# A change to a kernel

A Trainium2 kernel in raw Bass. Each change is traced through the code before it is run; then its result is given, and at the end why.

## The inputs

From the reference program:

~~~python
kernel_name = 'mk_sandwich_d1_jaxref_r8_4fcaf9'
~~~

The reference program's inputs, by name, type and shape:

~~~text
L0_attn_x: float32 [32, 256, 128]
L0_attn_in_proj_w: float32 [128, 512]
L0_attn_conv_w: float32 [256, 1, 3]
L0_attn_conv_b: float32 [256]
L0_attn_x_proj_w: float32 [256, 288]
L0_attn_dt_proj_w: float32 [256, 256]
L0_attn_dt_proj_b: float32 [256]
L0_attn_out_proj_w: float32 [256, 128]
L0_attn_A_log: float32 [256, 16]
L0_attn_D_param: float32 [256]
L0_ffn_gate_w: float32 [16, 128]
L0_ffn_Wg: float32 [16, 256, 128]
L0_ffn_Wu: float32 [16, 256, 128]
L0_ffn_Wd: float32 [16, 128, 256]
L0_ffn_Ws_g: float32 [256, 128]
L0_ffn_Ws_u: float32 [256, 128]
L0_ffn_Ws_d: float32 [128, 256]
~~~

## The kernel

This version passes the check below. Parts that the changes do not touch are left out, as marked.

~~~python
from contextlib import ExitStack
import numpy as np
import concourse.bass as bass
from concourse import mybir
F32 = mybir.dt.float32
BF16 = mybir.dt.bfloat16
ALU = mybir.AluOpType
ACT = mybir.ActivationFunctionType
AX = mybir.AxisListType
P = 128
# ... lines 11 to 16 stand in the diff
    TILES = TOK // P
    DI = a["w_z"].shape[1]
    H2 = DI // P
    NG = DI // 64
    NSP = 8
    PAIRS = B // 2
    N = 2 * S
    CH = N // P
    STEPS = H2 * 4
    ITEMS = 2 * STEPS
# ... lines 27 to 33 stand in the diff
        def sem(name, ctx=top):
            return ctx.enter_context(nc.semaphore(name))
        X = sb("X", [P, TILES, DM])
        ident = sb("ident", [P, P])
        stats = sb("stats", [P, TILES, 6])
        mv = sb("mv", [P, TILES, 2])
        lnv = sb("lnv", [P, TILES])
        rstd = sb("rstd", [P, TILES])
# ... lines 42 to 56 stand in the diff
            return ctx.enter_context(nc.sbuf_tensor(name, shape, dt))
        def sem(name):
            return ctx.enter_context(nc.semaphore(name))
        w_z = sb("w_z", [P, DI])
# ... lines 61 to 85 stand in the diff
        w_xdT = dup[:, 1, 1, 0, 0, :].rearrange("p (k n) -> p k n", k=2)
        w_dt = dup[:, 1, 1, 0, 1, :].rearrange("p (k n) -> p k n", k=2)
# ... lines 88 to 95 stand in the diff
        SMALL = 16 * len(small)
        x_in = [sem(f"x_in{i}") for i in range(4)]
        w_loaded = sem("w_loaded")
        conv_loaded = sem("conv_loaded")
        id_zero = sem("id_zero")
        id_ready = sem("id_ready")
# ... lines 102 to 104 left out
        decay_ready = sem("decay_ready")
        wc_ready = sem("wc_ready")
        skip_ready = sem("skip_ready")
        wp_ready = sem("wp_ready")
        wd_ready = sem("wd_ready")
        stats_ready = sem("stats_ready")
        mv_ready = sem("mv_ready")
        ln_ready = sem("ln_ready")
        rstd_ready = sem("rstd_ready")
# ... lines 114 to 125 stand in the diff
        mp_free = sem("mp_free")
# ... lines 127 to 143 stand in the diff
        BEFORE = (CONV0, CONV1, DELTA0, DELTA1, BC, Z0, Z1)
        before = BEFORE.index
        def place(n, stage):
            if is_at(n, 0):
                return 9 + stage - (stage > OUT)
            if is_at(n, PAIRS - 1):
                return 8 * n + 6
            return 8 * n + 8 + stage
        def over_pairs(eng, body):
            body(0, 0, 0, True, False)
            with eng.Fori(0, (PAIRS - 4) // 2) as j:
                body(2 * j + 1, 1, j, False, False)
                body(2 * j + 2, 0, j + 1, False, False)
            for n in range(PAIRS - 3, PAIRS):
# ... lines 158 to 167 stand in the diff
                if not (isinstance(no, int) and no == 0):
                    pe.wait_ge(mp_free, no)
                u = uz[:, 1 - par, 2:4, :]
                if stage in (CONV0, CONV1):
                    h = stage - CONV0
                    for tap in range(3):
                        last = nc.tensor.matmul(mp[:].rearrange("p (b t) -> p b t", b=2),
                                                w_conv[:, tap, h * P:(h + 1) * P],
                                                xhT[:, bass.ds(2 * m, 2), tap:tap + S], start=(tap == 0), stop=(tap == 2))
                elif stage in (Z0, Z1):
                    h = stage - Z0
                    last = nc.tensor.matmul(mp[:].rearrange("p (b t) -> p b t", b=2),
                                            w_z[:, h * P:(h + 1) * P],
                                            xhT[:, bass.ds(2 * m, 2), 1:S + 1], start=True, stop=True)
                elif stage in (DELTA0, DELTA1):
                    h = stage - DELTA0
                    pe.wait_ge(silu_done, m + 1)
                    for c in range(2):
                        last = nc.tensor.matmul(mp[:], w_delta[:, c, h * P:(h + 1) * P], u[:, c, :],
# ... lines 187 to 193 stand in the diff
                pe.wait_ge(gate_done, 2 * m + 2)
                for c in range(CH):
                    for h in range(H2):
                        last = nc.tensor.matmul(mp[:, c * DM:(c + 1) * DM], uz[:, par, h, c * P:(c + 1) * P],
                                                w_out[:, h, :], start=(h == 0), stop=(h == 1))
                last.then_inc(mp_ready, 1)
# ... lines 200 to 214 stand in the diff
                    if n >= 4:
                        pe.wait_ge(tp_free, n - 3)
                    for c in range(CH):
                        last = nc.tensor.transpose(tp[:, n % 4, c * P:(c + 1) * P], xh[:, n % 4, c, :], ident[:])
                    last.then_inc(tp_ready, 1)
            pe.wait_ge(id_ready, 1)
# ... lines 221 to 224 left out
            pe.wait_ge(tp_free, 1)
            project(CONV0, 0, 0, before(CONV0))
            project(CONV1, 0, 0, before(CONV1))
            for c in range(2):
                for r in range(2):
                    last = nc.tensor.matmul(wp[:, c, 0:DI], w_xdT[:, r, c * P:(c + 1) * P], w_dt[:, r, :],
                                            start=(r == 0), stop=(r == 1))
            last.then_inc(wp_ready, 1)
            pe.wait_ge(wd_ready, 1)
# ... lines 234 to 239 stand in the diff
            project(Z1, 0, 0, before(Z1))
            turn(3)
# ... lines 242 to 259 stand in the diff
                        sums(n, par, s - 1)
                    no = place(n, s)
                    if s == OUT:
                        if not first:
                            output(n - 1, 1 - par, no)
                    elif s in (CONV0, CONV1):
                        if not is_at(n, PAIRS - 2, PAIRS - 1):
                            project(s, n + 2, par, no)
                    elif not last:
# ... lines 269 to 296 stand in the diff
                    h = stage - CONV0
                    last = nc.scalar.activation(uz[:, 1 - par, 2 + h, :], mp[:], ACT.Identity, bias=conv_b[:, h:h + 1])
                elif stage in (Z0, Z1):
# ... lines 300 to 335 stand in the diff
                act.wait_ge(ln_ready, part + 1)
                nc.scalar.activation(rstd[:, t0:t1], lnv[:, t0:t1], ACT.Exp, scale=-0.5).then_inc(rstd_ready, 1)
            def turned(q):
                for n in range(QP * q, QP * q + QP):
                    act.wait_ge(tp_ready, n + 1)
                    nc.scalar.activation(xhT[:, 2 * n:2 * n + 2, 1:S + 1], tp[:, n % 4, :].rearrange("p (b t) -> p b t", b=2),
                                         ACT.Copy).then_inc(tp_free, 1)
            for tile, name in small:
                act.dma_start(tile, a[name]).then_inc(w_loaded, 16)
            act.dma_start(conv_rows, a["conv_w"].unsqueeze(0).broadcast_to([P, 3, DI])).then_inc(conv_loaded, 16)
            act.wait_ge(eps_ready, 1)
            inverse(0, 0, QT)
            act.wait_ge(decay_ready, 1)
            nc.scalar.activation(decay[:], decay[:], ACT.Exp).then_inc(exp_ready, 1)
# ... lines 350 to 353 left out
            act.wait_ge(mp_free, 2)
            nc.scalar.activation(uz[:, 1, 2:4, :], uz[:, 1, 2:4, :], ACT.Silu).then_inc(silu_done, 1)
            act.wait_ge(wp_ready, 1)
            nc.scalar.activation(w_delta[:], wp[:, :, 0:DI], ACT.Copy).then_inc(wd_ready, 1)
            nc.scalar.preload_act_table_set(LOG_EXP)
# ... lines 359 to 383 stand in the diff
                            act.wait_ge(mp_free, 8 * n + 6)
                            nc.scalar.activation(uz[:, par, 0:2, :], uz[:, par, 0:2, :], ACT.Silu).then_inc(silu_done, 1)
                        else:
                            evacuate(CONV1, n + 1, 1 - par, 8 if first else 8 * n + 7)
                            act.wait_ge(mp_free, 9 if first else 8 * n + 8)
                            nc.scalar.activation(uz[:, par, :, :], uz[:, par, :, :], ACT.Silu).then_inc(silu_done, 1)
                        nc.scalar.preload_act_table_set(LOG_EXP)
                    elif s == OUT + 1:
                        if not first:
                            evacuate(OUT, n - 1, 1 - par, no)
                    elif s == CONV0 + 1:
                        if not is_at(n, PAIRS - 2, PAIRS - 1):
                            evacuate(CONV0, n + 2, par, no)
# ... lines 397 to 440 stand in the diff
                    if i in (0, 8):
                        pool.wait_ge(dup_in[par][h], 64 * uses + 64)
                    if i == 0:
                        pool.wait_ge(b_in[par], 32 * uses + 32)
                    if i % 2 == 0 and not (first and i < RING):
                        pool.wait_ge(sum_done, STEPS * n + (i - RING) // 2 + 1)
# ... lines 447 to 473 stand in the diff
                    dve.wait_ge(silu_done, n + 2)
                nc.vector.tensor_tensor(uz[:, par, h, :], yp[:], uz[:, par, h, :], ALU.mult).then_inc(gate_done, 1)
            def statistics(t0, t1):
                for t in range(t0, t1):
                    nc.vector.bn_stats(stats[:, t, :], X[:, t, :]).then_inc(stats_ready, 1)
                for t in range(t0, t1):
                    dve.wait_ge(stats_ready, t + 1)
                    nc.vector.bn_aggr(mv[:, t, :], stats[:, t, :]).then_inc(mv_ready, 1)
            def norm(q):
                for n in range(QP * q, QP * q + QP):
                    if n >= 4:
                        dve.wait_ge(tp_ready, n - 3)
                    for c in range(CH):
                        t = CH * n + c
                        nc.vector.tensor_scalar(xh[:, n % 4, c, :], X[:, t, :], mv[:, t, 0:1], rstd[:, t:t + 1],
                                                ALU.subtract, ALU.mult).then_inc(xh_ready, 1)
            nc.vector.memset(eps[:], EPS).then_inc(eps_ready, 1)
# ... lines 491 to 503 stand in the diff
            dve.wait_ge(exp_ready, 1)
            nc.vector.tensor_scalar(decay[:], decay[:], -1.0, None, ALU.mult).then_inc(decay_ready, 1)
            for i in range(1, 4):
                dve.wait_ge(x_in[i], 16)
# ... lines 508 to 576 stand in the diff
                spread(2 * j + 2, 0, j + 1)
                spread(2 * j + 3, 1, j + 1)
# ... lines 579 to 585 stand in the diff
    FH = F // P
    PAIRS, N, CH = B // 2, 2 * S, 2 * S // P
    GB = P // E
    GROUPS = B // GB
    SLOTS = E * CAP
    EG = SLOTS // P
    Y = O
    with ExitStack() as ctx:
        def sb(name, shape, dt=F32, c=ctx):
            return c.enter_context(nc.sbuf_tensor(name, shape, dt))
        def ps(name, shape, c):
            return c.enter_context(nc.psum_tensor(name, shape, F32))
        def sems(c, *names):
            return [c.enter_context(nc.semaphore(n)) for n in names]
# ... lines 600 to 616 left out
        with ExitStack() as c:
# ... lines 618 to 630 left out
            tp, lp, yp = ps("tp3", [P, N], c), ps("lp3", [P, N], c), ps("yp3", [P, N], c)
# ... lines 632 to 644 left out
            soft, exp_done, sc_ready, turned_s, found, taken, spread, expanded, w_expanded, sl_ready, sl_out = sems(
# ... lines 646 to 649 left out
            so_ready, mo_ready, lo_ready, ro_ready, on_ready = sems(c, "so_ready", "mo_ready", "lo_ready", "ro_ready", "on_ready")
            sx_ready, mx_ready, lx_ready, rx_ready, x_ready = sems(c, "sx_ready", "mx_ready", "lx_ready", "rx_ready", "x_ready")
# ... lines 652 to 662 left out
            def _(sp):
                for tile, name in ((gate_wT, "gate_wT"), (wsgT, "wsgT"), (wsuT, "wsuT"), (wsdT, "wsdT")):
                    sp.dma_start(tile[:], a[name]).then_inc(wf_loaded, 16)
            @block.gpsimd
            def _(pool):
                nc.gpsimd.memset(mask_e[:], 0.0).then_inc(ones_set, 1)
                nc.gpsimd.memset(mask_b[:], 1.0).then_inc(ones_set, 1)
                nc.gpsimd.iota(i_t[:], pattern=[[1, S]], base=0, channel_multiplier=0).then_inc(iota_ready, 1)
                nc.gpsimd.iota(i_p[:], pattern=[[P, 2]], base=0, channel_multiplier=1).then_inc(iota_ready, 1)
                pool.wait_ge(ones_set, 2)
                nc.gpsimd.affine_select(out=mask_b[:], in_=mask_b[:], compare_op=ALU.is_ge, fill=0.0, base=0,
                                        pattern=[[-E, GB]], channel_multiplier=1).then_inc(masks_ready, 1)
                pool.wait_ge(masks_ready, 1)
                nc.gpsimd.affine_select(out=mask_b[:], in_=mask_b[:], compare_op=ALU.is_ge, fill=0.0, base=E - 1,
                                        pattern=[[E, GB]], channel_multiplier=-1).then_inc(masks_ready, 1)
                for n in range(GB):
                    if n:
# ... lines 680 to 689 stand in the diff
                                            best[:, g].unsqueeze(1).broadcast_to([P, E, CAP]), ALU.mult).then_inc(w_expanded, 1)
            @block.scalar
            def _(act):
                def inverse(g, mvt, r, l, ready, l_ready, r_ready):
                    act.wait_ge(ready, 2 * g + 2)
                    nc.scalar.activation(lno[:, l, bass.ds(g * GT, GT)], mvt[:, bass.ds(g * GT, GT), 1], ACT.Ln,
                                         scale=1.0 / P, bias=eps[:, 0:1]).then_inc(l_ready, 1)
                    act.wait_ge(l_ready, g + 1)
                    nc.scalar.activation(r[:, bass.ds(g * GT, GT)], lno[:, l, bass.ds(g * GT, GT)], ACT.Exp,
                                         scale=-0.5).then_inc(r_ready, 1)
# ... lines 700 to 938 left out
        XG = sb("XG", [P, E, B, CAP])
# ... lines 940 to 957 left out
def is_at(n, *values):
    return isinstance(n, int) and n in values
def gather(nc, XG, normed, idx_x, pick_b, col_t, load_weights, k):
    E, B, CAP = XG.shape[1:]
    SLOTS, GB, DM = E * CAP, pick_b.shape[1], k["DM"]
    with ExitStack() as c:
        def sb(name, shape, dt=F32):
            return c.enter_context(nc.sbuf_tensor(name, shape, dt))
# ... lines 966 to 970 left out
        xp = c.enter_context(nc.psum_tensor("xp", [P, 2, SLOTS], F32))
# ... lines 972 to 1022 left out
            def middle(n, par):
                act.wait_ge(rest_ready, n + 1)
                if not is_at(n, 0, 1):
                    act.wait_ge(xp_ready, n - 1)
                nc.scalar.activation(x_lo[:, par:par + 1, 0], xt[:, bass.ds(n, 1)], ACT.Copy).then_inc(mid_ready, 1)
# ... lines 1028 to 1066 left out
            def low(n, par):
                pool.wait_ge(mid_ready, n + 1)
                nc.gpsimd.tensor_tensor(x_lo[:, par:par + 1, 1], xt[:, bass.ds(n, 1)], x_lo[:, par:par + 1, 0], ALU.subtract
                                        ).then_inc(low_ready, 1)
# ... lines 1071 to 1082 left out
def run_experts(nc, XG, XO, first_out, weights, w_in, load_weights):
    E, B, CAP = XG.shape[1:]
    wg, wu, wd = weights
    FH = wd.shape[2]
    CB = B // 2
    M = CB * CAP
    DM = wd.shape[3]
    BT = P // CAP
    EP = P // CAP
    with ExitStack() as c:
        def sb(name, shape):
            return c.enter_context(nc.sbuf_tensor(name, shape, F32))
# ... lines 1095 to 1097 left out
        dp = c.enter_context(nc.psum_tensor("dpx", [P, 2, M], F32))
# ... lines 1099 to 1182 left out
def scatter(nc, X, Y, made, row_t, slot_i, slot_w, eps, out_v, k):
    S, DM, TILES = k["S"], k["DM"], k["TILES"]
    B, EG = k["B"], len(made)
# ... lines 1186 to 1188 left out
    DE = EG // 2
    AE = EG - DE
    slot_ib, slot_wb = (v[:].rearrange("p e g b -> p e (g b)") for v in (slot_i, slot_w))
    with ExitStack() as c:
        def sb(name, shape):
            return c.enter_context(nc.sbuf_tensor(name, shape, F32))
# ... lines 1195 to 1198 left out
        mean, lnv, rstd, shift = [sb(n, [P, TILES]) for n in ("mean5", "lnv5", "rstd5", "shift5")]
        yp = c.enter_context(nc.psum_tensor("yss", [P, 2, 512], F32))
# ... lines 1201 to 1248 left out
        def _(dve):
            def places(n, par):
                if not is_at(n, 0, 1):
                    dve.wait_ge(yp_ready, n - 1)
                for e in range(DE):
                    ins = nc.vector.tensor_scalar(put[:, par, e, :], row_t[:], slot_ib[:, e, bass.ds(n, 1)],
# ... lines 1255 to 1287 left out
            def add(g):
# ... lines 1289 to 1325 left out
def lay_out(inputs):
    i = {n.removeprefix("L0_"): np.asarray(v) for n, v in inputs.items()}
    DI, E, F, D = i["attn_out_proj_w"].shape[0], *i["ffn_Wg"].shape
    def rows(w):
        return np.ascontiguousarray(w.reshape(-1, P, w.shape[1]).transpose(1, 0, 2))
    wx = i["attn_x_proj_w"]
    bc = np.concatenate([wx[:, DI + 16:DI + 32], wx[:, DI:DI + 16]], 1)
    return {
        "x": np.ascontiguousarray(i["attn_x"]),
        "w_u": np.ascontiguousarray(i["attn_in_proj_w"][:, 0:DI]),
        "w_z": np.ascontiguousarray(i["attn_in_proj_w"][:, DI:]),
        "conv_w": np.ascontiguousarray(i["attn_conv_w"][:, 0, :].T),
# ... lines 1338 to 1344 stand in the diff
        "dskip": np.ascontiguousarray(i["attn_D_param"].reshape(-1, P).T),
        "gate_wT": np.ascontiguousarray(i["ffn_gate_w"].T),
        "wgT": np.ascontiguousarray(i["ffn_Wg"].transpose(2, 0, 1)),
        "wuT": np.ascontiguousarray(i["ffn_Wu"].transpose(2, 0, 1)),
        "wdT": np.ascontiguousarray(i["ffn_Wd"].reshape(E, D, F // P, P).transpose(3, 0, 2, 1)),
# ... lines 1350 to 1353 left out
~~~

## The check

Each version is built for the chip and then run in the instruction-level simulator with its race detector on. The run must end, and the outputs must be finite and agree with the reference within bounds. A version can fail by a data race, a semaphore race, a deadlock, NaN or inf, wrong values, a read of memory that it has not written, or a refusal by the build. The simulator fills memory that was never written with NaN and refuses most reads of bytes that still belong to an earlier tile.

## Change 1, to the kernel above

~~~diff
--- before.py
+++ after.py
@@ -11,6 +11,7 @@
 EPS = 1e-5
 LOG = "natural_log"
 LOG_EXP = "natural_log_exp_and_others"
+FAR = 3e38
 def build(nc, a, out):
     B, S, DM = a["x"].shape
     TOK = B * S
@@ -27,7 +28,7 @@
     SPI = 2
     x_v = a["x"].rearrange("b (c p) d -> p (b c) d", p=P)
     out_v = out.rearrange("b (c p) d -> p (b c) d", p=P)
-    b_rows = nc.dram_tensor("b_rows", (2, 16, N), F32, kind="Internal").ap()
+    bc_rows = nc.dram_tensor("bc_rows", (2, 32, N), F32, kind="Internal").ap()
     with ExitStack() as top:
         def sb(name, shape, dt=F32, ctx=top):
             return ctx.enter_context(nc.sbuf_tensor(name, shape, dt))
@@ -42,15 +43,17 @@
         eps = sb("eps", [P, 1])
         xhT = sb("xhT", [P, B, S + 2])
         O = xhT[:, :, 0:S].rearrange("p b (c d) -> p b c d", d=DM)
-        mamba(nc, a, X, xhT, O, ident, stats, mv, lnv, rstd, eps, x_v, b_rows,
+        x_back = [sem(f"x_back{i}") for i in range(2)]
+        mamba(nc, a, X, xhT, O, ident, stats, mv, lnv, rstd, eps, x_v, bc_rows, x_back,
               dict(B=B, S=S, DM=DM, TILES=TILES, DI=DI, H2=H2, NG=NG, NSP=NSP, PAIRS=PAIRS, N=N,
                    CH=CH, STEPS=STEPS, ITEMS=ITEMS, SPI=SPI))
-        experts(nc, a, X, O, xhT, ident, eps, out_v, dict(B=B, S=S, DM=DM, TILES=TILES))
-def mamba(nc, a, X, xhT, O, ident, stats, mv, lnv, rstd, eps, x_v, b_rows, k):
+        experts(nc, a, X, O, xhT, ident, eps, out_v, x_back, dict(B=B, S=S, DM=DM, TILES=TILES))
+def mamba(nc, a, X, xhT, O, ident, stats, mv, lnv, rstd, eps, x_v, bc_rows, x_back, k):
     B, S, DM, TILES, DI, H2, NG = (k[n] for n in ("B", "S", "DM", "TILES", "DI", "H2", "NG"))
     NSP, PAIRS, N, CH, STEPS, ITEMS, SPI = (
         k[n] for n in ("NSP", "PAIRS", "N", "CH", "STEPS", "ITEMS", "SPI"))
     RING = 8
+    LAG = 4
     SP1 = S + 2
     with ExitStack() as ctx:
         def sb(name, shape, dt=F32):
@@ -61,25 +64,25 @@
         w_conv = sb("w_conv", [P, 3, DI])
         conv_b = sb("conv_b", [P, H2])
         w_delta = sb("w_delta", [P, 2, DI])
-        w_bc = sb("w_bc", [P, 2, P])
+        w_bc = sb("w_bc", [P, 2, 32])
         dt_b = sb("dt_b", [P, H2])
         w_out = sb("w_out", [P, 2, DM])
         decay = sb("decay", [P, NG * NSP])
         dskip = sb("dskip", [P, H2])
+        neg_ident = sb("neg_ident", [P, P])
         skip_diag = sb("skip_diag", [P, H2, P])
         fold = sb("fold", [P, 64])
-        pick = sb("pick", [P, NSP, P], BF16)
         uz = sb("uz", [P, 2, 4, N])
         dd = sb("dd", [P, 2, H2, N])
-        relux, absx = dd[:, 0], dd[:, 1]
-        onep = sb("onep", [P, H2, N])
+        delta, absx = dd[:, 0], dd[:, 1]
+        relux = sb("relux", [P, H2, N])
+        logx = sb("logx", [P, H2, N])
         dup = sb("dup", [P, 2, 2, H2, 2, N])
-        bcf = sb("bcf", [P, N])
-        c3 = sb("c3", [P, 2, N], BF16)
+        bcf = sb("bcf", [32, N])
         b_dup = sb("b_dup", [P, 2, NSP, N])
+        c_dup = X[:].rearrange("p (k t) d -> p k (t d)", k=2).rearrange("p k (s n) -> p k s n", s=NSP)
         states = sb("states", [P, RING, SPI, N])
-        da = ctx.enter_context(nc.psum_tensor("da", [P, 2, SPI, N], F32))
-        cb = ctx.enter_context(nc.psum_tensor("cb", [P, SPI, N], F32))
+        da = ctx.enter_context(nc.psum_tensor("da", [P, 3, SPI, N], F32))
         yp = ctx.enter_context(nc.psum_tensor("yp", [P, N], F32))
         mp = ctx.enter_context(nc.psum_tensor("mp", [P, N], F32))
         xh = dup[:, 1, 0].rearrange("p h g (c d) -> p (h g) c d", d=DM)
@@ -88,8 +91,8 @@
         w_rest = dup[:, 1, 1, 1].rearrange("p g n -> p (g n)")
         w_u = w_rest[:, 0:DI]
         conv_rows = w_rest[:, DI:4 * DI].rearrange("p (k n) -> p k n", k=3)
-        tp = da[:].rearrange("p k s n -> p (k s) n")
-        wp = cb
+        tp = da[:, 0:2].rearrange("p k s n -> p (k s) n")
+        wp = da[:, 2]
         QT, QP = TILES // 4, PAIRS // 4
         small = [(w_u, "w_u"), (w_z[:], "w_z"), (conv_b[:], "conv_b"), (w_xdT, "w_xdT"), (w_dt, "w_dt"),
                  (w_bc[:], "w_bc"), (dt_b[:], "dt_b"), (w_out[:], "w_out"), (decay[:], "a_log"), (dskip[:], "dskip")]
@@ -114,12 +117,11 @@
         xh_ready = sem("xh_ready")
         tp_ready = sem("tp_ready")
         tp_free = sem("tp_free")
-        da_zeroed = sem("da_zeroed")
         da_ready = sem("da_ready")
         dbu_ready = sem("dbu_ready")
         scan_done = sem("scan_done")
-        hc_ready = sem("hc_ready")
-        cb_ready = sem("cb_ready")
+        hc_dve = sem("hc_dve")
+        hc_pool = sem("hc_pool")
         sum_done = sem("sum_done")
         gate_done = sem("gate_done")
         mp_ready = sem("mp_ready")
@@ -127,17 +129,15 @@
         silu_done = sem("silu_done")
         sp_exp = sem("sp_exp")
         sp_one = sem("sp_one")
-        sp_ready = sem("sp_ready")
+        sp_log = sem("sp_log")
         sp_lost = sem("sp_lost")
-        sp_fixed = sem("sp_fixed")
+        sp_sum = sem("sp_sum")
+        far_set = sem("far_set")
         delta_ready = sem("delta_ready")
-        du_ready = [sem(f"du_ready{h}") for h in range(H2)]
-        c_hi = sem("c_hi")
-        c_rest = sem("c_rest")
-        c_mid = sem("c_mid")
-        c3_ready = sem("c3_ready")
+        du_ready = sem("du_ready")
         rows_out = [sem(f"rows_out{i}") for i in range(2)]
         b_in = [sem(f"b_in{i}") for i in range(2)]
+        c_in = [sem(f"c_in{i}") for i in range(2)]
         dup_in = [[sem(f"dup_in{i}{h}") for h in range(H2)] for i in range(2)]
         block = ctx.enter_context(nc.Block())
         DELTA0, DELTA1, OUT, BC, Z0, Z1, CONV0, CONV1 = range(8)
@@ -158,10 +158,30 @@
                 body(n, n % 2, n // 2, False, n == PAIRS - 1)
         def item(i):
             return i // 8, SPI * (i % 8 // 2), i % 2
-        def factors_of(i, par):
-            return onep if i == 2 else da[:, (i - (i > 2) + par) % 2]
+        ON_POOL = (1, 4, 7, 10, 13)
+        POOL_C = len(ON_POOL)
+        DVE_C = ITEMS - POOL_C
+        BUFFER = (0, 1, 2, 0, 1, 2, 0, 2, 0, 2, 0, 1, 2, 0, 1, 2)
+        SOFT, SOFT_FIRST, BEFORE_SOFT, AFTER_SOFT = 1, 2, 4, 11
+        def on_pool(i):
+            return i in ON_POOL
+        def pool_c(n, i):
+            return POOL_C * n + sum(j <= i for j in ON_POOL)
+        def dve_c(n, i):
+            return DVE_C * n + i + 1 - sum(j <= i for j in ON_POOL)
+        def user_before(i):
+            j = i - 1
+            while BUFFER[j % ITEMS] != BUFFER[i]:
+                j -= 1
+            return j
+        def soft(m):
+            return da[:, SOFT_FIRST if is_at(m, 0) else SOFT]
         def first_columns(v):
-            return v.rearrange("p k (b t) -> p (k b) t", b=2)[:, :, 0:1]
+            return v.rearrange("p h (b t) -> p (h b) t", b=2)[:, :, 0:1]
+        def later_columns(v):
+            return v.rearrange("p h (b t) -> p (h b) t", b=2)[:, :, 1:S]
+        def rows_count(m):
+            return before(BC) + 1 if is_at(m, 0) else 8 * m + 4
         @block.tensor
         def _(pe):
             def project(stage, m, par, no):
@@ -187,7 +207,7 @@
                                                 start=(c == 0), stop=(c == 1))
                 elif stage == BC:
                     for c in range(2):
-                        last = nc.tensor.matmul(mp[:], w_bc[:, c, :], u[:, c, :], start=(c == 0), stop=(c == 1))
+                        last = nc.tensor.matmul(mp[0:32, :], w_bc[:, c, :], u[:, c, :], start=(c == 0), stop=(c == 1))
                 last.then_inc(mp_ready, 1)
             def output(m, par, no):
                 pe.wait_ge(mp_free, no)
@@ -200,15 +220,26 @@
             def sums(m, par, step):
                 h, q = step // 4, step % 4
                 if q == 0:
-                    if not (isinstance(m, int) and m == 0 and h == 0):
+                    if not (is_at(m, 0) and h == 0):
                         pe.wait_ge(gate_done, 2 * m + h)
                     nc.tensor.matmul(yp[:], skip_diag[:, h, :], uz[:, 1 - par, 2 + h, :], start=True, stop=False,
                                      skip_group_check=True)
+                pe.wait_ge(hc_dve, dve_c(m, 2 * step + 1))
+                if on_pool(2 * step + 1):
+                    pe.wait_ge(hc_pool, pool_c(m, 2 * step + 1))
                 for s in range(SPI):
                     for i in range(2):
                         last = nc.tensor.matmul(yp[64 * i:64 * i + 64, :], fold[:], states[:, (2 * step + i) % RING, s, :],
                                                 start=False, stop=(q == 3 and s == SPI - 1), skip_group_check=True)
                 last.then_inc(sum_done, 1)
+            def softplus(m):
+                pe.wait_ge(sp_lost, m + 1)
+                for h in range(H2):
+                    nc.tensor.matmul(soft(m)[:, h, :], neg_ident[:], logx[:, h, :], start=False, stop=False,
+                                     skip_group_check=True)
+                    last = nc.tensor.matmul(soft(m)[:, h, :], neg_ident[:], relux[:, h, :], start=False, stop=True,
+                                            skip_group_check=True)
+                last.then_inc(sp_sum, 1)
             def turn(q):
                 for n in range(QP * q, QP * q + QP):
                     pe.wait_ge(xh_ready, CH * (n + 1))
@@ -234,6 +265,8 @@
             project(DELTA0, 0, 0, before(DELTA0))
             project(DELTA1, 0, 0, before(DELTA1))
             project(BC, 0, 0, before(BC))
+            pe.wait_ge(skip_ready, H2 + 2)
+            softplus(0)
             turn(1)
             project(Z0, 0, 0, before(Z0))
             turn(2)
@@ -242,18 +275,8 @@
             for no, stage in enumerate((CONV0, CONV1)):
                 project(stage, 1, 1, len(BEFORE) + no)
             pe.wait_ge(tp_free, PAIRS)
-            pe.wait_ge(id_ready, 4)
-            pe.wait_ge(skip_ready, H2 + 1)
             def body(n, par, uses, first, last):
                 for s in range(STEPS):
-                    if not (first and s == 0):
-                        pe.wait_ge(hc_ready, ITEMS * n + 2 * s)
-                    if s == 0:
-                        pe.wait_ge(c3_ready, n + 1)
-                    for i in range(SPI):
-                        mm = nc.tensor.matmul(cb[:, i, :], pick[:, SPI * (s % 4) + i, :], c3[:, par, :],
-                                              start=True, stop=True)
-                    mm.then_inc(cb_ready, 1)
                     if s == 0 and not first:
                         sums(n - 1, 1 - par, STEPS - 1)
                     if s in (1, 2):
@@ -269,28 +292,34 @@
                         project(s, n + 1, 1 - par, no)
                     if s > 2:
                         sums(n, par, s - 1)
+                    if s == 3 and not last:
+                        softplus(n + 1)
             over_pairs(pe, body)
-            pe.wait_ge(hc_ready, ITEMS * PAIRS)
             sums(PAIRS - 1, (PAIRS - 1) % 2, STEPS - 1)
             output(PAIRS - 1, (PAIRS - 1) % 2, 8 * (PAIRS - 1) + 7)
         @block.scalar
         def _(act):
-            def decays(n, par, uses, first, i):
+            def free(n, i):
+                if on_pool(i):
+                    act.wait_ge(scan_done, ITEMS * n + i + 1)
+                else:
+                    act.wait_ge(hc_dve, dve_c(n, i))
+            def decays(n, par, uses, first, last, i):
                 h, s0, g = item(i)
-                factors = factors_of(i, par)
+                factors = da[:, BUFFER[i]]
                 if i in (0, 8):
                     act.wait_ge(dup_in[par][i // 8], 64 * uses + 64)
-                if i == 2:
-                    act.wait_ge(delta_ready, H2 * (n + 1))
-                elif not (first and i < 2):
-                    act.wait_ge(scan_done, ITEMS * n + i - 1 - (i in (3, 4)))
-                src = dup[:, par, 0, h, g, :].rearrange("p (b t) -> p b t", b=2)
+                j = user_before(i)
+                if not (first and j < 0):
+                    m, j = (n, j) if j >= 0 else (n - 1, j + ITEMS)
+                    if i == AFTER_SOFT and not last:
+                        act.wait_ge(du_ready, n + 2)
+                    else:
+                        free(m, j)
                 for s in range(SPI):
                     col = (2 * h + g) * NSP + s0 + s
-                    last = nc.scalar.activation(
-                        factors[:, s, :].rearrange("p (b t) -> p b t", b=2)[:, :, 1:S], src[:, :, 1:S],
-                        ACT.Exp, scale=decay[:, col:col + 1])
-                last.then_inc(da_ready, 1)
+                    ins = nc.scalar.activation(factors[:, s, :], dup[:, par, 0, h, g, :], ACT.Exp, scale=decay[:, col:col + 1])
+                ins.then_inc(da_ready, 1)
             def evacuate(stage, m, par, no):
                 act.wait_ge(mp_ready, no + 1)
                 if stage in (CONV0, CONV1):
@@ -300,36 +329,30 @@
                     last = nc.scalar.activation(uz[:, par, stage - Z0, :], mp[:], ACT.Copy)
                 elif stage in (DELTA0, DELTA1):
                     h = stage - DELTA0
-                    if stage == DELTA0 and not is_at(m, 0):
-                        act.wait_ge(delta_ready, H2 * m)
                     nc.scalar.activation(absx[:, h, :], mp[:], ACT.Abs, bias=dt_b[:, h:h + 1])
                     last = nc.scalar.activation(relux[:, h, :], mp[:], ACT.Relu, bias=dt_b[:, h:h + 1])
                 elif stage == OUT:
                     last = nc.scalar.activation(O[:, bass.ds(2 * m, 2)], mp[:].rearrange("p (b c d) -> p b c d", b=2, d=DM),
                                                 ACT.Copy)
                 last.then_inc(mp_free, 1)
-            def softplus(m, no):
+            def negative_exp(m, no):
                 act.wait_ge(mp_free, no + 1)
                 nc.scalar.activation(absx, absx, ACT.Exp, scale=-1.0).then_inc(sp_exp, 1)
+            def log(m):
+                if not is_at(m, 0):
+                    free(m - 1, BEFORE_SOFT)
                 act.wait_ge(sp_exp, m + 1)
-                nc.scalar.activation(onep[:], absx, ACT.Identity, bias=1.0).then_inc(sp_one, 1)
-            def log(m):
-                act.wait_ge(sp_lost, m + 1)
-                nc.scalar.activation(onep[:], onep[:], ACT.Ln).then_inc(sp_ready, 1)
+                nc.scalar.activation(soft(m), absx, ACT.Identity, bias=1.0).then_inc(sp_one, 1)
+                act.wait_ge(sp_one, m + 1)
+                nc.scalar.activation(logx[:], soft(m), ACT.Ln).then_inc(sp_log, 1)
+            def softplus(m):
+                act.wait_ge(sp_sum, m + 1)
+                nc.scalar.activation(later_columns(delta), later_columns(soft(m)), ACT.Copy, scale=-1.0).then_inc(delta_ready, 1)
             def parts(m, par, uses, no):
                 act.wait_ge(mp_ready, no + 1)
-                if not (isinstance(m, int) and m == 0):
-                    act.wait_ge(c3_ready, m)
+                if not is_at(m, 0):
                     act.wait_ge(rows_out[1 - par], 16 * (uses + par))
-                    if not (isinstance(m, int) and m == 1):
-                        act.wait_ge(cb_ready, STEPS * (m - 1))
-                nc.scalar.activation(bcf[:], mp[:], ACT.Copy)
-                nc.scalar.activation(c3[:, par, :], mp[:], ACT.Copy).then_inc(c_hi, 1)
-                act.wait_ge(c_hi, m + 1)
-                act.sem_inc(mp_free, 1)
-            def middle(m, par):
-                act.wait_ge(c_rest, m + 1)
-                nc.scalar.activation(c3[64:P, par, :], bcf[64:P, :], ACT.Copy).then_inc(c_mid, 1)
+                nc.scalar.activation(bcf[:], mp[0:32, :], ACT.Copy).then_inc(mp_free, 1)
             def inverse(part, t0, t1):
                 act.wait_ge(mv_ready, t1)
                 nc.scalar.activation(lnv[:, t0:t1], mv[:, t0:t1, 1], ACT.Ln, bias=eps[:, 0:1]).then_inc(ln_ready, 1)
@@ -359,25 +382,25 @@
             inverse(1, QT, TILES)
             evacuate(DELTA0, 0, 0, before(DELTA0))
             evacuate(DELTA1, 0, 0, before(DELTA1))
-            softplus(0, before(DELTA1))
+            negative_exp(0, before(DELTA1))
             log(0)
             parts(0, 0, 0, before(BC))
-            middle(0, 0)
+            softplus(0)
             turned(1)
             evacuate(Z0, 0, 0, before(Z0))
             turned(2)
             evacuate(Z1, 0, 0, before(Z1))
             turned(3)
             evacuate(CONV0, 1, 1, len(BEFORE))
-            act.wait_ge(da_zeroed, 1)
+            act.wait_ge(tp_free, PAIRS)
             act.wait_ge(decay_ready, 2)
             def body(n, par, uses, first, last):
                 nxt = uses + par if not isinstance(n, int) else (n + 1) // 2
-                if not first:
-                    nc.scalar.preload_act_table_set(LOG_EXP)
                 for s in range(STEPS):
-                    for i in ((0, 2, 1), (3,))[s] if s < 2 else (2 * s, 2 * s + 1):
-                        decays(n, par, uses, first, i)
+                    for i in (2 * s, 2 * s + 1):
+                        decays(n, par, uses, first, last, i)
+                        if i == 6 and not last:
+                            log(n + 1)
                     no = place(n, s - 1)
                     if s == 0:
                         if last:
@@ -397,44 +420,33 @@
                     elif last:
                         pass
                     elif s == BC + 1:
-                        log(n + 1)
+                        softplus(n + 1)
                         parts(n + 1, 1 - par, nxt, no)
                     else:
                         if s == DELTA0 + 1:
                             act.wait_ge(dup_in[par][1], 64 * uses + 64)
                         evacuate(s - 1, n + 1, 1 - par, no)
                         if s == DELTA1 + 1:
-                            softplus(n + 1, no)
-                        if s == Z0 + 1:
-                            middle(n + 1, 1 - par)
+                            negative_exp(n + 1, no)
             over_pairs(act, body)
             evacuate(OUT, PAIRS - 1, (PAIRS - 1) % 2, 8 * (PAIRS - 1) + 7)
             act.wait_ge(mp_free, 8 * (PAIRS - 1) + 8)
         @block.gpsimd
         def _(pool):
-            def delta(m, par):
-                pool.wait_ge(sp_ready, m + 1)
-                pool.wait_ge(sp_fixed, m + 1)
-                pool.wait_ge(silu_done, m + 1)
-                for h in range(H2):
-                    nc.gpsimd.tensor_tensor(dd[:, 0, h], dd[:, 0, h], onep[:, h], ALU.add).then_inc(delta_ready, 1)
-                    pool.wait_ge(delta_ready, H2 * m + h + 1)
-                    nc.gpsimd.tensor_tensor(dd[:, 1, h], dd[:, 0, h], uz[:, 1 - par, 2 + h, :], ALU.mult).then_inc(du_ready[h], 1)
+            def times_c(n, par, uses, i):
+                s0 = item(i)[1]
+                if i == ON_POOL[0]:
+                    pool.wait_ge(c_in[par], 32 * uses + 32)
+                pool.wait_ge(scan_done, ITEMS * n + i + 1)
+                nc.gpsimd.tensor_tensor(states[:, i % RING], states[:, i % RING], c_dup[:, par, s0:s0 + SPI, :], ALU.mult
+                                        ).then_inc(hc_pool, 1)
             nc.gpsimd.memset(ident[:], 0.0).then_inc(id_zero, 1)
-            nc.gpsimd.memset(pick[:], 0.0).then_inc(id_zero, 1)
-            pool.wait_ge(id_zero, 2)
+            pool.wait_ge(id_zero, 1)
             nc.gpsimd.affine_select(out=ident[:], in_=ident[:], compare_op=ALU.not_equal, fill=1.0,
                                     base=0, pattern=[[-1, P]], channel_multiplier=1).then_inc(id_ready, 1)
             nc.gpsimd.memset(xhT[:, :, 0:1], 0.0).then_inc(pads_ready, 1)
             nc.gpsimd.memset(xhT[:, :, SP1 - 1:SP1], 0.0).then_inc(pads_ready, 1)
-            v = pick[:].rearrange("p s (h j) -> p s h j", h=2)
-            for n, off in enumerate((0, 64, 96)):
-                if n:
-                    pool.wait_ge(id_ready, n + 1)
-                nc.gpsimd.affine_select(out=v, in_=v, compare_op=ALU.not_equal, fill=1.0, base=-off,
-                                        pattern=[[-1, NSP], [-NSP, 2], [0, 64]],
-                                        channel_multiplier=1).then_inc(id_ready, 1)
-            delta(0, 0)
+            nc.gpsimd.memset(first_columns(delta), FAR).then_inc(far_set, 1)
             def body(n, par, uses, first, last):
                 for i in range(ITEMS):
                     h, s0, g = item(i)
@@ -447,27 +459,29 @@
                     nc.gpsimd.tensor_tensor(states[:, i % RING], b_dup[:, par, s0:s0 + SPI, :],
                                             dup[:, par, 1, h, g, :].unsqueeze(1).broadcast_to([P, SPI, N]),
                                             ALU.mult).then_inc(dbu_ready, 1)
-                    if i == 11 and not last:
-                        delta(n + 1, 1 - par)
+                    if on_pool((i - LAG) % ITEMS):
+                        if i >= LAG:
+                            times_c(n, par, uses, i - LAG)
+                        elif not first:
+                            times_c(n - 1, 1 - par, 0, i - LAG + ITEMS)
             over_pairs(pool, body)
+            for i in ON_POOL:
+                if i >= ITEMS - LAG:
+                    times_c(PAIRS - 1, (PAIRS - 1) % 2, 0, i)
         @block.vector
         def _(dve):
-            def softplus(m):
-                dve.wait_ge(sp_one, m + 1)
-                nc.vector.scalar_tensor_tensor(absx, onep[:], -1.0, absx, ALU.add, ALU.subtract).then_inc(sp_lost, 1)
-                dve.wait_ge(sp_lost, m + 1)
-                nc.vector.tensor_tensor(relux, relux, absx, ALU.subtract).then_inc(sp_fixed, 1)
-            def split(m, par):
-                dve.wait_ge(c_hi, m + 1)
-                nc.vector.tensor_tensor(bcf[64:P, :], bcf[64:P, :], c3[64:P, par, :], ALU.subtract).then_inc(c_rest, 1)
-            def low(m, par):
-                dve.wait_ge(c_mid, m + 1)
-                nc.vector.tensor_tensor(c3[96:P, par, :], bcf[96:P, :], c3[96:P, par, :], ALU.subtract).then_inc(c3_ready, 1)
-            def times_c(n, i):
+            def times_c(n, par, i):
+                s0 = item(i)[1]
                 dve.wait_ge(scan_done, ITEMS * n + i + 1)
-                if i % 2 == 0:
-                    dve.wait_ge(cb_ready, STEPS * n + i // 2 + 1)
-                nc.vector.tensor_tensor(states[:, i % RING], states[:, i % RING], cb[:], ALU.mult).then_inc(hc_ready, 1)
+                nc.vector.tensor_tensor(states[:, i % RING], da[:, BUFFER[i]], c_dup[:, par, s0:s0 + SPI, :], ALU.mult
+                                        ).then_inc(hc_dve, 1)
+            def lost(m):
+                dve.wait_ge(sp_log, m + 1)
+                nc.vector.scalar_tensor_tensor(soft(m), soft(m), -1.0, absx, ALU.add, ALU.subtract).then_inc(sp_lost, 1)
+            def inputs(m, par):
+                dve.wait_ge(delta_ready, m + 1)
+                nc.vector.scalar_tensor_tensor(dd[:, 1], soft(m), -1.0, uz[:, 1 - par, 2:4, :], ALU.mult, ALU.mult
+                                               ).then_inc(du_ready, 1)
             def gate(n, par, h):
                 dve.wait_ge(sum_done, STEPS * n + 4 * h + 4)
                 if h == 0:
@@ -491,13 +505,14 @@
             dve.wait_ge(x_in[0], 16)
             statistics(0, QT)
             dve.wait_ge(w_loaded, SMALL)
-            nc.vector.tensor_scalar(decay[:], decay[:], 60.0, None, ALU.min).then_inc(decay_ready, 1)
+            nc.vector.tensor_scalar(decay[:], decay[:], 60.0, -80.0, ALU.min, ALU.max).then_inc(decay_ready, 1)
             dve.wait_ge(conv_loaded, 16)
             nc.vector.tensor_tensor(w_conv[:], conv_rows, w_u.unsqueeze(1).broadcast_to([P, 3, DI]), ALU.mult
                                     ).then_inc(wc_ready, 1)
             dve.wait_ge(id_ready, 1)
             for h in range(H2):
                 nc.vector.tensor_scalar(skip_diag[:, h, :], ident[:], dskip[:, h:h + 1], None, ALU.mult).then_inc(skip_ready, 1)
+            nc.vector.tensor_scalar(neg_ident[:], ident[:], -1.0, None, ALU.mult).then_inc(skip_ready, 1)
             nc.vector.tensor_tensor(fold[:], ident[:, 0:64], ident[:, 64:P], ALU.add).then_inc(skip_ready, 1)
             dve.wait_ge(rstd_ready, 1)
             norm(0)
@@ -508,69 +523,73 @@
                 statistics(i * QT, (i + 1) * QT)
             dve.wait_ge(rstd_ready, 2)
             norm(1)
-            softplus(0)
-            split(0, 0)
-            low(0, 0)
+            lost(0)
+            inputs(0, 0)
             norm(2)
             norm(3)
-            dve.wait_ge(tp_free, PAIRS)
-            nc.vector.memset(first_columns(da[:].rearrange("p k s n -> p (k s) n")), 0.0).then_inc(da_zeroed, 1)
-            dve.wait_ge(da_zeroed, 1)
             def body(n, par, uses, first, last):
                 for i in range(ITEMS):
+                    ring, factors = states[:, i % RING], da[:, BUFFER[i]]
+                    dve.wait_ge(da_ready, ITEMS * n + i + 1)
+                    dve.wait_ge(dbu_ready, ITEMS * n + i + 1)
+                    to = ring if on_pool(i) else factors
+                    nc.vector.tensor_tensor_scan(to.rearrange("p s t -> p (s t)"), factors.rearrange("p s t -> p (s t)"),
+                                                 ring.rearrange("p s t -> p (s t)"),
+                                                 0.0, ALU.mult, ALU.add).then_inc(scan_done, 1)
+                    if i == 0 and not first:
+                        times_c(n - 1, 1 - par, ITEMS - 1)
                     if i == 1:
-                        dve.wait_ge(delta_ready, H2 * (n + 1))
-                        nc.vector.memset(first_columns(onep[:]), 0.0).then_inc(da_zeroed, 1)
-                    if i == 2:
-                        dve.wait_ge(da_zeroed, n + 2)
-                    dve.wait_ge(da_ready, ITEMS * n + i + 1 + (i == 1))
-                    dve.wait_ge(dbu_ready, ITEMS * n + i + 1)
-                    nc.vector.tensor_tensor_scan(states[:, i % RING].rearrange("p s t -> p (s t)"),
-                                                 factors_of(i, par)[:].rearrange("p s t -> p (s t)"),
-                                                 states[:, i % RING].rearrange("p s t -> p (s t)"),
-                                                 0.0, ALU.mult, ALU.add).then_inc(scan_done, 1)
-                    if i:
-                        times_c(n, i - 1)
-                    elif not first:
-                        times_c(n - 1, ITEMS - 1)
-                    if i == 2 and not first:
+                        dve.wait_ge(c_in[par], 32 * uses + 32)
+                    if i and not on_pool(i - 1):
+                        times_c(n, par, i - 1)
+                    if i == 3 and not first:
                         gate(n - 1, 1 - par, 1)
-                    if i == 10:
+                    if i == 6 and not last:
+                        lost(n + 1)
+                    if i == 9 and not last:
+                        inputs(n + 1, 1 - par)
+                    if i == 11:
                         gate(n, par, 0)
-                    if i == 5 and not last:
-                        softplus(n + 1)
-                    if i == 10 and not last:
-                        split(n + 1, 1 - par)
-                    if i == 12 and not last:
-                        low(n + 1, 1 - par)
             over_pairs(dve, body)
-            times_c(PAIRS - 1, ITEMS - 1)
+            times_c(PAIRS - 1, (PAIRS - 1) % 2, ITEMS - 1)
             gate(PAIRS - 1, (PAIRS - 1) % 2, 1)
             dve.wait_ge(gate_done, 2 * PAIRS)
         @block.sync
         def _(sp):
             def spread(m, par, uses):
-                sp.wait_ge(c_hi, m + 1)
-                if not (isinstance(m, int) and m < 2):
-                    sp.wait_ge(b_in[par], 32 * uses)
-                    sp.wait_ge(dbu_ready, ITEMS * (m - 1))
-                    sp.wait_ge(da_ready, ITEMS * (m - 1))
-                sp.dma_start(b_rows[par], bcf[16:32, :]).then_inc(rows_out[par], 16)
-                sp.wait_ge(rows_out[par], 16 * uses + 16)
-                for sh in range(2):
-                    sp.dma_start(b_dup[64 * sh:64 * sh + 64, par],
-                                 b_rows[par, NSP * sh:NSP * sh + NSP, :].unsqueeze(0).broadcast_to([64, NSP, N])
-                                 ).then_inc(b_in[par], 16)
-                for h in range(H2):
-                    sp.wait_ge(du_ready[h], m + 1)
+                rows = bc_rows[par].rearrange("(k s) n -> k s n", k=4)
+                def broadcast(dst, first, arrived):
+                    for sh in range(2):
+                        sp.dma_start(dst[64 * sh:64 * sh + 64], rows[first + sh].unsqueeze(0).broadcast_to([64, NSP, N])
+                                     ).then_inc(arrived, 16)
+                def channels(h):
                     for g in range(2):
                         for sh in range(2):
                             sp.dma_start(dup[64 * sh:64 * sh + 64, par, :, h, g, :],
                                          dd[64 * g:64 * g + 64, :, h]).then_inc(dup_in[par][h], 16)
+                if not is_at(m, 0, 1):
+                    sp.wait_ge(b_in[par], 32 * uses)
+                    sp.wait_ge(c_in[par], 32 * uses)
+                    sp.wait_ge(dbu_ready, ITEMS * m - ITEMS)
+                    sp.wait_ge(da_ready, ITEMS * m - ITEMS)
+                sp.wait_ge(mp_free, rows_count(m))
+                sp.dma_start(bc_rows[par], bcf[:]).then_inc(rows_out[par], 16)
+                sp.wait_ge(rows_out[par], 16 * uses + 16)
+                broadcast(b_dup[:, par], 2, b_in[par])
+                sp.wait_ge(du_ready, m + 1)
+                channels(0)
+                if is_at(m, 0, 1):
+                    sp.wait_ge(xh_ready, TILES // 2 * (m + 1))
+                else:
+                    sp.wait_ge(hc_pool, POOL_C * (m - 1))
+                    sp.wait_ge(hc_dve, DVE_C * m - DVE_C)
+                broadcast(c_dup[:, par], 0, c_in[par])
+                channels(1)
             for i in range(4):
                 if i == 1:
                     sp.wait_ge(w_loaded, SMALL)
                 sp.dma_start(X[:, i * QT:(i + 1) * QT, :], x_v[:, i * QT:(i + 1) * QT, :]).then_inc(x_in[i], 16)
+            sp.wait_ge(far_set, 1)
             spread(0, 0, 0)
             spread(1, 1, 0)
             with sp.Fori(0, (PAIRS - 2) // 2) as j:
@@ -579,7 +598,13 @@
             for i in range(2):
                 sp.wait_ge(rows_out[i], 16 * PAIRS // 2)
                 sp.wait_ge(b_in[i], 32 * PAIRS // 2)
-def experts(nc, a, X, O, xhT, ident, eps, out_v, k):
+                sp.wait_ge(c_in[i], 32 * PAIRS // 2)
+            for i in range(2):
+                half = slice(i * TILES // 2, (i + 1) * TILES // 2)
+                sp.wait_ge(hc_dve, DVE_C * (PAIRS - 1 + i))
+                sp.wait_ge(hc_pool, POOL_C * (PAIRS - 1 + i))
+                sp.dma_start(X[:, half, :], x_v[:, half, :]).then_inc(x_back[i], 16)
+def experts(nc, a, X, O, xhT, ident, eps, out_v, x_back, k):
     B, S, DM, TILES = (k[n] for n in ("B", "S", "DM", "TILES"))
     E, F = a["wgT"].shape[1:]
     CAP = int(S * 2.0 / E)
@@ -680,10 +705,12 @@
                         pool.wait_ge(masks_ready, n + 2)
                     nc.gpsimd.affine_select(out=mask_e[:], in_=mask_e[:], compare_op=ALU.not_equal, fill=1.0,
                                             base=-E * n, pattern=[[-1, E]], channel_multiplier=1).then_inc(masks_ready, 1)
-                with pool.Fori(0, PAIRS) as n:
-                    pool.wait_ge(on_ready, CH * n + CH)
-                    gx = X[:, bass.ds(CH * n, CH), :].rearrange("p (b c) d -> p b c d", c=2)
-                    nc.gpsimd.tensor_tensor(gx, gx, O[:, bass.ds(2 * n, 2)], ALU.add).then_inc(x_ready, 1)
+                for half in range(2):
+                    pool.wait_ge(x_back[half], 16)
+                    with pool.Fori(half * PAIRS // 2, (half + 1) * PAIRS // 2) as n:
+                        pool.wait_ge(on_ready, CH * n + CH)
+                        gx = X[:, bass.ds(CH * n, CH), :].rearrange("p (b c) d -> p b c d", c=2)
+                        nc.gpsimd.tensor_tensor(gx, gx, O[:, bass.ds(2 * n, 2)], ALU.add).then_inc(x_ready, 1)
                 for g in range(GROUPS):
                     pool.wait_ge(found, GROUPS * (CAP // 8 - 1) + g + 1)
                     nc.gpsimd.tensor_tensor(w_x[:, g].rearrange("p (e c) -> p e c", e=E), me,
@@ -1338,7 +1365,7 @@
         "conv_b": np.ascontiguousarray(i["attn_conv_b"].reshape(-1, P).T),
         "w_xdT": rows(wx[:, 0:DI].T),
         "w_dt": rows(i["attn_dt_proj_w"]),
-        "w_bc": rows(np.concatenate([bc] * 4, 1)),
+        "w_bc": rows(bc),
         "dt_b": np.ascontiguousarray(i["attn_dt_proj_b"].reshape(-1, P).T),
         "w_out": rows(i["attn_out_proj_w"]),
         "a_log": np.ascontiguousarray(i["attn_A_log"].reshape(DI // 64, 64, 2, 8).transpose(2, 1, 0, 3).reshape(P, -1)),
~~~

### Trace

1. The hunks in order.
   - `FAR` constant; DRAM `bc_rows` has 32 rows; new `x_back` semaphores.
   - `LAG = 4`; `w_bc` narrows to 32 columns; `neg_ident`, `relux`, `logx` are added; `pick`, `c3`, `onep`, `cb` go; `c_dup` is a view of `X`; `da` gets 3 buffers; `tp`, `wp` alias `da`.
   - Semaphores `hc_dve`, `hc_pool`, `sp_log`, `sp_sum`, `far_set`, `c_in`; a single `du_ready`.
   - Tables `ON_POOL`, `BUFFER`, and counts `pool_c`, `dve_c`, `user_before`, `soft`, `rows_count`.
   - PE: `BC` writes `mp[0:32]`; `sums` waits on the new semaphores; new `softplus`; the `cb` broadcast matmuls and the `hc_ready` waits are gone.
   - ACT: `free`, `decays`, `negative_exp`, `log`, `softplus`, `parts`.
   - Pool: `times_c` for five items, and the FAR memset.
   - DVE: scan into ring or `da`, `times_c`, `lost`, `inputs`.
   - SP: `spread` rewritten; X is reloaded at the end.
   - Experts: Pool waits for `x_back`. Host: `w_bc` is `rows(bc)`.

2. Does space fit? `c_dup` needs X to hold 2*8*N floats, and `STEPS = H2*4` with `ITEMS = 16` gives H2 = 2. The old PSUM use was 4+2+1+1 tiles of N; the new one is 6+1+1. Both are eight, so PSUM is unchanged. With N = 512, SBUF changes per partition by +512 (neg_ident), -2048 (pick), -768 (w_bc), +4096 (one extra tile of softplus), -2048 (c3), about -256 bytes. That closes.

3. Are operands legal? Pool touches `states`, `b_dup`, `dup`, `c_dup`, all SBUF. DVE `times_c` takes `da` from PSUM and `c_dup` from SBUF; the scan takes factors from PSUM and the ring from SBUF; `lost` and `inputs` have one PSUM tensor each. The Trainium skill's PSUM page allows a VectorE instruction one PSUM tensor input, so these hold.

4. Does FAR give NaN? Decay is clamped to [-80, 60], then Exp, then times -1: magnitudes run from 1.8e-35 to about 1e26. FAR times the smallest is about 5e3, so Exp gives 0; the largest gives -inf, and the ScalarE page states that Exp of -Inf is 0. `inputs` reads `soft`, not delta, so FAR never enters `dd[:, 1]`. `far_set` precedes `spread`. Closed.

5. Softplus seeds PSUM from DVE and accumulates with `start=False`. Could a clear written-bit drop the seed? The PSUM page says such a matmul overwrites where the bit is clear. Then only the seed, `onep - 1 - e`, a rounding residue near 6e-8, is lost; `-log - relux` still adds up, since the first matmul sets the bits for the second. The value effect is tiny, at most on the first use of each buffer.

6. Buffer rotation. BUFFER 1 is used by items 1, 4, 11, 14. `log(n+1)` after item 6 calls `free(n, 4)`; item 4 is on Pool, so it waits `scan_done` 16n+5, after which the factors are dead. Item 11 waits `du_ready` n+2, which is `inputs(n+1)`. `soft(0)` sits in buffer 2; item 2 follows item 0's `dup_in` wait, which follows `du_ready` 1. The rotation is ordered.

7. `spread` counts: `rows_count(0)` = 5, which `parts(0)` supplies; m = 1: place(0, BC) = 11, wait 12; m = 2: 19, wait 20; m = 15: 123, wait 124. `b_in`, `c_in` take 32 per use. `c_dup[:, 0]` covers the first half of X, and `xh_ready` TILES//2 closes the reads of it. For m = 2, `hc_pool` 5 and `hc_dve` 11 are all of pair 0. These match.

8. Deadlock at start: `skip_ready` reaches H2+2 = 4 through two `skip_diag`, `neg_ident` and `fold`. PE `softplus(0)` waits for `lost(0)`, which follows `norm(1)`; `norm(1)` needs `tp_ready` 1 to 4 from turn(0). `norm(2)` needs turn(1), which follows `softplus(0)`. No cycle.

9. Steady state: Pool `times_c` of item i runs in iteration i+4: 1 at 5, 4 at 8, 7 at 11, 10 at 14, 13 at the next pair's 1. Pool at i = 8 waits `sum_done` 8n+1 (step 0, items 0 and 1), which needs item 1, done at iteration 5. At i = 12 it waits step 2, whose item 4 was done at 8. No hang appears.

10. Now the wait of `sums`: `pe.wait_ge(hc_dve, dve_c(m, 2 * step + 1))` and then `if on_pool(2 * step + 1): pe.wait_ge(hc_pool, ...)`. The matmuls read `states[:, (2 * step + i) % RING]` for i = 0 and 1. Step 0: items 0, 1; item 1 is on Pool and waited. Step 1: items 2, 3, both DVE. Step 2: items 4, 5; item 5 is DVE, so no Pool wait is made, yet item 4 is in `ON_POOL`. Step 3: item 7, waited. Step 5: items 10, 11; again only the even one is on Pool.

11. Does another chain order Pool's item 4 before step 2? `dve_c(n, 5)` = 11n+6-2 = 11n+4, counting items 0, 2, 3, 5. DVE's item 5 product comes after scan 6, which waits `dbu_ready` 16n+7, Pool's iteration 6. Pool's item 4 product is in iteration 8, later in Pool order. PE's earlier Pool wait (step 0) covers item 1 only, 5n+1. The BC project before `sums(2)` waits `mp_free` from ACT's `evacuate(OUT)`, behind `decays` 6 and 7, whose waits are `hc_dve` items 3 and 5 and, through `log`, `scan_done` of item 4: none is `hc_pool`. For item 4 the scan writes the ring itself, and Pool then rewrites slot 4 in place.

12. So on n = 0, step 2, PE reads slot 4 after waiting only for scan 5 and DVE's item 5, while Pool reads and writes slot 4 with nothing between. The removed `hc_ready` wait had covered every item. The Pool product sits behind dbu 7 and 8, the latter gated by `sum_done`, so the read may well come first and use h without C. Step 5 with item 10 (Pool iteration 14) repeats the gap.

13. Weighing: the space, the operands, FAR, the rotation and the counts hold. The unordered pair of PE's fold matmul and Pool's `times_c` on `states` slots 4 and 2 is present in every pair on every schedule; wrong values would follow only on some timings. The race detector should report the data race first.

Verdict before the run: it fails with a data race (chance of passing: 4 in 100).

### Result

The version produced NaN or inf.

~~~text
NonfiniteError: dt.float32@dup_set:[[8192, 128], [1, 512]]_scaled_and_biased has 128 nonfinite elements, 0.1953125%
~~~

## Trying a fix

The message names `dup_set`, 128 partitions by 512 columns, after scale and bias: the argument of the `Exp` in `decays`. Each slice holds two `FAR` columns, one per batch. The 128 nonfinite elements of 65536 (0.1953125%) fit 64 partitions times two columns, likely the half with the larger state rates. There 3e38 times a `decay` magnitude above about 1.13 overflows before `Exp`. `FAR = 3e38` set it off; step 4 accepted the infinity, but the check refuses it. A repair that keeps `FAR` needs every product finite and still large enough for `Exp` to give 0. The bounds -80 and 60 leave no such constant, so `FAR` and the new lower bound change together. Separately, steps 10 to 12 show that `sums` lacks the Pool wait for even items 4 and 10; that wait is added too.

~~~diff
--- before.py
+++ after.py
@@ -12,5 +12,5 @@
 LOG = "natural_log"
 LOG_EXP = "natural_log_exp_and_others"
-FAR = 3e38
+FAR = 1e12
 def build(nc, a, out):
     B, S, DM = a["x"].shape
@@ -226,5 +226,5 @@
                                      skip_group_check=True)
                 pe.wait_ge(hc_dve, dve_c(m, 2 * step + 1))
-                if on_pool(2 * step + 1):
+                if on_pool(2 * step) or on_pool(2 * step + 1):
                     pe.wait_ge(hc_pool, pool_c(m, 2 * step + 1))
                 for s in range(SPI):
@@ -506,5 +506,5 @@
             statistics(0, QT)
             dve.wait_ge(w_loaded, SMALL)
-            nc.vector.tensor_scalar(decay[:], decay[:], 60.0, -80.0, ALU.min, ALU.max).then_inc(decay_ready, 1)
+            nc.vector.tensor_scalar(decay[:], decay[:], 60.0, -20.0, ALU.min, ALU.max).then_inc(decay_ready, 1)
             dve.wait_ge(conv_loaded, 16)
             nc.vector.tensor_tensor(w_conv[:], conv_rows, w_u.unsqueeze(1).broadcast_to([P, 3, DI]), ALU.mult
~~~

Magnitudes now run from 2.1e-9 to 1.14e26, so the products run from about 2e3 to 1.14e38: finite, and `Exp` gives 0. A rate raised to exp(-20) changes a factor by about one fp32 rounding or less. `pool_c` already counts the even item, and Pool reaches items 4 and 10 in iterations 8 and 14, which need only steps 0 and 3, so no cycle. A further hidden ordering fault or the lost softplus seed remains the risk. Chance of passing: 80 in 100.

The patched version passed the check.

The run confirms that the patched version passes; it was not run on a chip. The smaller `FAR` and tighter bound cure the overflow, and the Pool wait closes the gap of steps 10 to 12, though no run tested either alone. Given up are rates below exp(-20). "About one fp32 rounding or less" fails once delta exceeds about 29. "Need only steps 0 and 3" is false: iteration 8 also waits for `dup_in[par][h]`, and both products wait for their scans. The conclusion that there is no cycle stands.

## Why change 1 failed

The rule comes from the message: the checker tests the product of input and scale before the function is applied. Before the change no such value existed: `decays` ran Exp on columns `1:S`, and a memset kept the first columns of the factors at 0. On a chip the result would be right: the ScalarE page gives Exp of -Inf after the affine as 0, the value wanted there.

The trace in hindsight. Step 4 went wrong. It found that "the largest gives -inf" and closed it because Exp of -Inf is 0. That settles the chip's result, but the check also fails a version on NaN or inf. The step also tested only the extremes of the clamp and passed over ordinary scales.

Step 13 therefore counted FAR among the things that hold and misranked the faults. Item 0's activation runs before any `sums`, so the overflow is met first.

The second fault, in steps 10 to 12, holds in the code, and the patched version waits for items 4 and 10 too. The race itself was never reported, since the earlier error ended the run and the one patch mended both. One link of step 11 is false for the first pair: with n = 0 there is no `evacuate(OUT)`, and the BC project waits for `evacuate(DELTA1)`, behind `decays` 4 and 5. None of those waits is `hc_pool` either, so the gap stands. The counts in steps 2, 6, 7 and 9 stand on a recount.

To carry over. When a change plants a huge sentinel that an activation multiplies by a scale, compute the scaled value against the fp32 maximum for ordinary scales too. A harmless final result does not excuse an infinite intermediate where the check tests values on the way.
